# A change to a kernel

A Trainium2 kernel in raw Bass. Each change is traced through the code before it is run; then its result is given, and at the end why.

## The inputs

From the reference program:

~~~python
kernel_name = 'mk_gnn_preln_d1_gnn_r8_4bba0d'
~~~

The reference program's inputs, by name, type and shape:

~~~text
x: float32 [12500, 128]
src: int32 [400000]
dst: int32 [400000]
edge_attr_20: float32 [400000, 20]
edge_weight: float32 [400000]
L0_gnn_W_in2f: float32 [128, 128]
L0_gnn_W_f1: float32 [128, 20]
L0_gnn_b_f1: float32 [128]
L0_gnn_W_f2: float32 [128, 128]
L0_gnn_b_f2: float32 [128]
L0_gnn_W_o1: float32 [128, 128]
L0_gnn_b_o1: float32 [128]
L0_gnn_W_o2: float32 [128, 128]
L0_gnn_b_o2: float32 [128]
~~~

## The kernel

This version passes the check below. Parts that the changes do not touch are left out, as marked.

~~~python
import numpy as np
import concourse.bass as bass
from concourse import mybir
from contextlib import ExitStack
F32, BF16, I32, U16 = mybir.dt.float32, mybir.dt.bfloat16, mybir.dt.int32, mybir.dt.uint16
ALU = mybir.AluOpType
ACT = mybir.ActivationFunctionType
AX = mybir.AxisListType
LANES = 128
TILES_U = 4
UNIT = LANES * TILES_U
UNITS_P = 2
PAIR = UNIT * UNITS_P
TILES_P = TILES_U * UNITS_P
# ... lines 15 to 20 stand in the diff
NODE_G = 4
GROUP = NODE_G * NODE_P
H_TILES = 4
H_GROUP = H_TILES * LANES
# ... lines 25 to 27 left out
H_FROM = 28
# ... lines 29 to 32 left out
SIZES = [112, 112, 112, 112, 112, 80, 60, 40, 28, 16]
# ... lines 34 to 40 left out
BUFS = 3
SEG_LAG = 8
# ... lines 43 to 55 left out
class Count:
    def __init__(self, base, per_iter=0, i=None):
        self.base, self.per_iter, self.i = base, per_iter, i
    def value(self, times=1, plus=0):
        fixed = self.base * times + plus
        return fixed if self.i is None else self.i * (self.per_iter * times) + fixed
    def over(self, ways):
        return Count(self.base // ways, self.per_iter // ways, self.i)
def wait_for(eng, sem, at, times=1, plus=0):
    v = at.value(times, plus)
    if at.i is None and v <= 0:
        return
    eng.wait_ge(sem, v)
def build(nc, n_nodes, n_edges, n_real, F, R, t):
    n_units = n_edges // UNIT
    n_pairs = n_units // UNITS_P
    n_tiles = n_edges // LANES
    rounds = len(SIZES)
    starts = [sum(SIZES[:r]) for r in range(rounds + 1)]
    assert starts[rounds] == n_units and n_units % CHUNK == 0
    chunks = n_units // CHUNK
# ... lines 77 to 79 left out
    assert n_nodes <= n_pad and NODE_P == BUCKETS
# ... lines 81 to 84 left out
    h_full = n_nodes // LANES
    h_rest_rows = n_nodes - h_full * LANES
    assert h_rows >= n_nodes + WINDOW - 1
    x_chunks = [(0, 1), (1, H_AHEAD)] + [(g, min(g + 4, n_h)) for g in range(H_AHEAD, n_h, 4)]
# ... lines 89 to 94 stand in the diff
    fill_rows = CAP - FILLED
    zero_cols = fill_rows // LANES * ROW
    mid_step = CHUNK // 2
    first_item, first_sum = [0], [0]
    items_of = {}
    for r in range(rounds):
        some = TOGETHER[TILES_R[r]]
        per = BUCKETS // some
        for j in range(per):
            at = starts[r + 1] + SEG_LAG + (j * SIZES[r + 1] // per if r + 1 < rounds else j)
            items_of.setdefault(at, []).append((r, j))
        first_item.append(first_item[r] + per)
# ... lines 107 to 112 stand in the diff
    with ctx:
        def sb(name, shape, dt=F32, stack=ctx):
            return stack.enter_context(nc.sbuf_tensor(name, shape, dt))
        def ps(name, shape, dt=F32):
            return ctx.enter_context(nc.psum_tensor(name, shape, dt))
        def sem(name):
            return ctx.enter_context(nc.semaphore(name))
        ident = sb("ident", [LANES, LANES])
        ident_bf = sb("ident_bf", [LANES, LANES], BF16)
        before = sb("before", [LANES, LANES], BF16)
# ... lines 123 to 126 left out
        iota = sb("iota", [LANES, NODE_P])
        seed_row = sb("seed_row", [1, BUFS, BUCKETS])
        lane = sb("lane", [LANES, 1])
        eps = sb("eps", [LANES, 1])
# ... lines 131 to 136 stand in the diff
        bias_f2 = sb("bias_f2", [LANES, F])
        bias_o1 = sb("bias_o1", [F, 1])
        bias_gelu = sb("bias_gelu", [F, 1])
        bias_lin = sb("bias_lin", [F, 1])
        bias_o2 = sb("bias_o2", [NODE_P, F])
        last_row = sb("last_row", [LANES, rounds])
# ... lines 143 to 146 left out
        win_first = sb("win_first", [1, n_pairs], I32)
        win_limit = sb("win_limit", [1, n_pairs])
        win_row = sb("win_row", [LANES, n_pairs])
        win_i = sb("win_i", [LANES, n_pairs], I32)
# ... lines 151 to 156 left out
        src_i = sb("src_i", [LANES, r_tiles], I32)
        quot = sb("quot", [LANES, r_tiles], I32)
        same_l = sb("same_l", [LANES, 2, CHUNK])
        dst_i = sb("dst_i", [CHUNK, UNIT], I32)
# ... lines 161 to 167 stand in the diff
        act1 = sb("act1", [F, 2, UNIT])
        pick = sb("pick", [LANES, 2, UNIT], BF16)
        hg = sb("hg", [LANES, 2, TILES_U, F])
        msg = sb("msg", [LANES, RING, TILES_U, ROW])
# ... lines 172 to 181 left out
        with ExitStack() as ahead_only:
# ... lines 183 to 186 left out
            h_parts = sb("h_parts", [LANES, H_DEEP, H_TILES, PARTS, F], BF16, ahead_only)
        agg = sb("agg", [F, rows_l, NODE_P])
        seg = sb("seg", [LANES, SEGS, SLOT_T, ROW])
        seg_hot = sb("seg_hot", [LANES, SEGS, SLOT_T, NODE_P])
        x_out = sb("x_out", [NODE_P, DEEP, NODE_G, F])
# ... lines 192 to 197 stand in the diff
        p_z = ps("p_z", [LANES, BANK])
        p_w = [ps(f"p_w{v}", [LANES, TILES_U, F]) for v in range(2)]
        p_h = ps("p_h", [LANES, TILES_U, F])
        p_pos = ps("p_pos", [LANES, BANK])
        p_iota = ps("p_iota", [LANES, BANK])
        p_out = [p_z, p_pos]
# ... lines 204 to 216 left out
        s_zrow = sem("s_zrow")
        s_scaled = sem("s_scaled")
        s_red = sem("s_red")
        s_prep = sem("s_prep")
# ... lines 221 to 226 stand in the diff
        s_go = sem("s_go")
        s_e16 = [sem(f"s_e16{q}") for q in range(chunks)]
        s_reach, s_reach_ld = sem("s_reach"), sem("s_reach_ld")
        s_win_row = sem("s_win_row")
# ... lines 231 to 234 left out
        s_attr = [sem(f"s_attr{q}") for q in range(2)]
# ... lines 236 to 239 left out
        s_z, s_gelu, s_smu, s_w, s_pick, s_ph, s_hg, s_msg, s_key = (
            sem(n) for n in ("s_z", "s_gelu", "s_smu", "s_w", "s_pick", "s_ph", "s_hg", "s_msg", "s_key"))
# ... lines 242 to 244 left out
        g_ld, g_win, g_z, g_gelu, g_smu, g_w, g_ph, g_hg, g_msg, g_keyed, g_hot, g_seg, g_agg, g_clear = (
            sem(n) for n in ("g_ld", "g_win", "g_z", "g_gelu", "g_smu", "g_w", "g_ph", "g_hg", "g_msg", "g_keyed", "g_hot",
                             "g_seg", "g_agg", "g_clear"))
# ... lines 248 to 261 left out
        assert last_groups * NODE_G == last_rows
        def peel(rnd):
            return PEEL_FIRST if rnd == 0 else PEEL if rnd < LOOPED else SIZES[rnd] // BODY
        def h_ready(p):
            return min(n_h, H_AHEAD + max(0, p - H_LAND))
        def h_at(st, lag):
            at = st.c - H_FROM - lag
            if st.i is not None or st.rnd > 0 or at < 0 or at % 2:
                return None
            g = H_AHEAD + at // 2
# ... lines 272 to 278 left out
        class Item:
            def __init__(self, rnd, j, i=None, per=0):
                self.rnd, self.tiles, self.some = rnd, TILES_R[rnd], TOGETHER[TILES_R[rnd]]
                self.x = Count(first_item[rnd] + j, per, i)
# ... lines 283 to 286 left out
                self.n = Count(first_sum[rnd] + (j // 2 if pair else j), per // 2, i)
# ... lines 288 to 290 left out
        class Beat:
            def __init__(self, rnd, i, c):
                self.rnd, self.i, self.c = rnd, i, c
            def first(self, back):
                return starts[self.rnd] + self.c - back
            def has(self, back=0):
                return self.i is not None or 0 <= self.first(back) < n_units
            def at(self, back=0):
                return Count(self.first(back), BODY if self.i is not None else 0, self.i)
            def pair(self, back=0):
                return Count(self.first(back) // 2, BODY // 2 if self.i is not None else 0, self.i)
            def rnd_of(self, back=0):
                return self.rnd if self.first(back) >= starts[self.rnd] or self.i is not None else self.rnd - 1
            def opens(self, back=0):
# ... lines 305 to 310 stand in the diff
                return (self.c - back) % 2
            def ring(self, back=0):
                return (self.c - back) % RING
            def items(self, back=0):
                if self.i is None:
                    return [Item(r, j) for r, j in items_of.get(self.first(back), ())]
                return [Item(self.rnd - 1, self.c - SEG_LAG - back, self.i, BODY)] if self.rnd > 0 else []
            def group(self, back=0):
                g = self.first(back) - n_units - SEG_LAG
                return g if self.i is None and 0 <= g < n_groups else None
        def beats(eng, step, tail=True):
            for rnd in range(rounds):
                for c in range(BODY * peel(rnd)):
                    step(Beat(rnd, None, c))
                if peel(rnd) < SIZES[rnd] // BODY:
                    with eng.Fori(peel(rnd), SIZES[rnd] // BODY) as i:
                        for c in range(BODY):
                            step(Beat(rnd, i, c))
            for c in range(SEG_LAG + n_groups + TAIL_MORE if tail else 1):
                step(Beat(rounds, None, c))
# ... lines 331 to 339 left out
        def _(sp):
            def load_x(k):
                lo, hi = (g * H_TILES for g in x_chunks[k])
                if hi <= h_full:
                    sp.dma_start(x_all[:, lo:hi, :], x_view[:, lo:hi, :]).then_inc(s_x[k], 16)
                else:
# ... lines 346 to 352 stand in the diff
            sp.dma_start(bias_f2[:, :], t["biases"][0, 0, :].partition_broadcast(LANES)).then_inc(s_ld, 16)
            sp.dma_start(win_i[:, :], t["dst_first"][0, :].partition_broadcast(LANES)).then_inc(s_firsts, 16)
            sp.dma_start(unit_first[:, :], t["unit_first"]).then_inc(s_firsts, 16)
# ... lines 356 to 365 stand in the diff
                             h_parts[:, g % H_DEEP, :, :, :].rearrange("p n s f -> p n (s f)")).then_inc(s_hst[g % H_DEEP], 16)
            sp.wait_ge(s_pool, 5)
            sp.wait_ge(s_first, 16)
# ... lines 369 to 375 stand in the diff
                sp.sem_inc(s_carry, 1)
                sp.dma_start(ends[:, q, :], ends16[:, bass.ds(p.value() * PAIR, PAIR)].to_broadcast([LANES, PAIR])
                             ).then_inc(s_ends[q], 16)
                first = sp.value_load(win_first[0:1, bass.ds(p.value(), 1)], min_val=0, max_val=n_nodes - 1)
                if p.i is None:
                    ready = h_ready(p.base)
# ... lines 382 to 384 left out
                sp.sem_inc(s_carry, 1)
                sp.dma_start(win[:, q, :], h3[bass.ds(first, WINDOW), :]).then_inc(s_win[q], 16)
            def load_buckets(it):
                if it.x.i is None and it.x.base == first_item[it.rnd]:
# ... lines 389 to 393 left out
                sp.sem_inc(s_carry, 1)
                rows = bucket_rows[it.rnd % BUFS][bass.ds(it.bucket, it.some), 0:it.tiles * LANES, :]
                sp.dma_start(seg[:, it.slot, 0:it.some * it.tiles, :].rearrange("p (l n) f -> p l (n f)", l=it.some),
                             rows.rearrange("l (p n) f -> p l (n f)", n=it.tiles)).then_inc(s_segld[it.slot], 16)
# ... lines 398 to 403 stand in the diff
                    load_buckets(it)
                if st.i is None and st.rnd == chunks and st.c == 0:
                    sp.wait_ge(s_prep, PREPS * chunks)
                    for q in range(chunks):
# ... lines 408 to 410 left out
                if st.i is None and st.rnd == rounds - 2 and st.c % LOADS_EVERY == 0 and st.c // LOADS_EVERY < DEEP:
# ... lines 412 to 414 left out
            def node_loads(g, turn):
                deep, before = g % DEEP, turn * (n_groups // DEEP) + g // DEEP
                sp.wait_ge(s_out[deep], 48 * before)
                rows = slice(g * NODE_G, (g + 1) * NODE_G)
                for lo, hi in lots:
                    sp.dma_start(x_out[lo:hi, deep, :, :], x_rows[lo:hi, rows, :]).then_inc(s_xl[deep], 16)
# ... lines 421 to 424 left out
                for k in range(DEEP):
                    sp.wait_ge(s_out[k], 48 * turns * (n_groups // DEEP))
            beats(sp, step)
            all_stored(1)
# ... lines 429 to 438 stand in the diff
                all_stored(2)
            if_general(sp, everywhere)
# ... lines 441 to 446 stand in the diff
            pool.iota(lane[:, :], pattern=[[0, 1]], base=0, channel_multiplier=1,
                      allow_small_or_imprecise_dtypes=True)
            pool.iota(iota[:, :], pattern=[[1, NODE_P]], base=0, channel_multiplier=0,
                      allow_small_or_imprecise_dtypes=True)
            pool.iota(iota_bf[:, :], pattern=[[1, BUCKETS]], base=0, channel_multiplier=0,
                      allow_small_or_imprecise_dtypes=True)
            pool.iota(win_limit[:, :], pattern=[[H_GROUP, n_pairs]], base=H_GROUP * (H_AHEAD - H_LAND) - WINDOW, channel_multiplier=0,
                      allow_small_or_imprecise_dtypes=True)
            pool.iota(seed_row[:, :, :], pattern=[[buf_rows // SPACE, BUFS], [1, BUCKETS]], base=0, channel_multiplier=0,
# ... lines 456 to 459 left out
            for m in (ident, ident_bf):
                pool.affine_select(out=m[:, :], in_=m[:, :], compare_op=ALU.not_equal, fill=1.0, base=0,
                                   pattern=[[-1, LANES]], channel_multiplier=1).then_inc(s_pool, 1)
            pool.affine_select(out=before[:, :], in_=before[:, :], compare_op=ALU.is_gt, fill=0.0, base=0,
                               pattern=[[1, LANES]], channel_multiplier=-1).then_inc(s_pool2, 1)
            pool.affine_select(out=not_before[:, :], in_=not_before[:, :], compare_op=ALU.is_ge, fill=0.0, base=0,
                               pattern=[[-1, LANES]], channel_multiplier=1).then_inc(s_pool2, 1)
            pool.memset(attr[:, :, :], 1.0).then_inc(s_pool, 1)
            def scatter(n, slot, tiles=TILES_U):
# ... lines 469 to 471 left out
                pool.sem_inc(s_go, 1)
                for k in range(tiles):
                    pool.indirect_dma_start(out=sorted_rows[:, :],
                                            out_offset=bass.IndirectOffsetOnAxis(ap=row_idx[:, slot, k:k + 1], axis=0),
                                            in_=msg[:, slot, k, :], in_offset=None).then_inc(s_scat[slot], 16)
            def step(st):
# ... lines 478 to 484 left out
                if st.has(1):
                    n = st.at(1)
                    scatter(n, st.ring(1), TILES_U if n.i is not None else max(0, min(TILES_U, real_tiles - n.base * TILES_U)))
# ... lines 488 to 495 left out
            def everywhere():
                rows = seg[:, :, :, :].rearrange("p a b c -> p (a b c)").bitcast(BF16)[:, 0:TILES_U * PARTS * F].rearrange(
                    "p (k f) -> p k f", k=TILES_U)
                pool.wait_ge(s_seg, first_item[rounds])
                with pool.Fori(0, n_units) as u:
                    pool.wait_ge(g_ld, u * 32 + 32)
                    pool.sem_inc(s_go, 1)
                    for k in range(TILES_U):
                        pool.indirect_dma_start(out=rows[:, k, :], out_offset=None, in_=h3[:, :],
                                                in_offset=bass.IndirectOffsetOnAxis(ap=g_dst[:, k:k + 1], axis=0),
# ... lines 506 to 510 left out
        def _(act):
# ... lines 512 to 514 left out
            def cast_round(r):
# ... lines 516 to 518 left out
                act.copy(dst_u[:, :], dst_i[:, :]).then_inc(s_cast, 1)
            def store_round(r):
                act.wait_ge(s_cast, r + 1)
                act.dma_start(ends16[0, r * CHUNK * UNIT:(r + 1) * CHUNK * UNIT].rearrange("(p e) -> p e", e=UNIT), dst_u[:, :]
                              ).then_inc(s_e16[r], 16)
            def deviations(lo, hi):
                act.wait_ge(s_ag, hi)
                cols = slice(lo * H_TILES, hi * H_TILES)
                act.activation(rstd[:, cols], mean_var[:, cols, 1], ACT.Sqrt, bias=eps[:, :]).then_inc(s_sqrt, 1)
# ... lines 528 to 536 left out
            def transposed(g):
# ... lines 538 to 540 left out
                act.copy(hT[:, g % 2, :, :], p_seg[0][:, :].rearrange("p (k n) -> p k n", k=H_TILES)).then_inc(s_hTs, 1)
            def first_part(g):
# ... lines 543 to 545 left out
                act.copy(h_parts[:, g % H_DEEP, :, 0, :], p_seg[1][:, :].rearrange("p (k n) -> p k n", k=H_TILES)).then_inc(s_h0, 1)
            def second_part(g):
                act.wait_ge(s_hr, g + 1)
                act.copy(h_parts[:, g % H_DEEP, :, 1, :], h_rest[:, :, :]).then_inc(s_h1, 1)
            def store_h(g):
                act.wait_ge(s_h2, g + 1)
                act.dma_start(h3_view[:, g * H_TILES:(g + 1) * H_TILES, :],
                              h_parts[:, g % H_DEEP, :, :, :].rearrange("p n s f -> p n (s f)")).then_inc(s_hst[g % H_DEEP], 16)
# ... lines 554 to 566 stand in the diff
            transposed(1)
            first_part(0)
            second_part(0)
            transposed(2)
# ... lines 571 to 576 stand in the diff
            act.wait_ge(s_weight, 16)
            def gelu_of(n, v):
                wait_for(act, s_z, n, 1, 1)
                wait_for(act, s_smu, n, 1, -1)
                act.activation(gelu[:, v, :], p_z[:, :], ACT.Gelu, scale=SMU_S).then_inc(s_gelu, 1)
            def keys(n, slot, rnd):
                wait_for(act, s_scat[slot], n.over(RING), 16 * TILES_U)
                act.activation(msg[:, slot, :, F], node_p[:, bass.ds(n.value(TILES_U), TILES_U)], ACT.Copy,
                               bias=float(LANES * (rnd + 1))).then_inc(s_key, 1)
            def weigh(n, v):
                wait_for(act, s_ph, n, 1, 1)
                wait_for(act, s_msg, n, 1, -1)
                for k in range(TILES_U):
                    last = act.activation(hg[:, v, k, :], p_h[:, k, :], ACT.Copy, scale=weight[:, bass.ds(n.value(TILES_U, k), 1)])
                last.then_inc(s_hg, 1)
            def limits(n, slot, rnd):
                wait_for(act, s_idx, n, 1, 1 - RING)
                tiles = bass.ds(n.value(TILES_U), TILES_U)
                act.activation(place_max[:, slot, :], node_l[:, tiles], ACT.Identity, scale=float(SPACE), bias=last_row[:, rnd:rnd + 1])
                act.activation(start_at[:, slot, :], earlier[:, tiles], ACT.Copy).then_inc(s_limit, 1)
            def add_to_bias(n, v):
                if n.i is None and n.base == 0:
                    act.wait_ge(s_bank, 1)
                wait_for(act, s_msg, n, 1, -1)
                act.copy(p_w[v][:, :, :], bias_f2[:, :].unsqueeze(1).to_broadcast([LANES, TILES_U, F])).then_inc(s_bias, 1)
            def step(st):
                if st.has(0):
                    gelu_of(st.at(), st.v())
# ... lines 605 to 622 left out
                if st.has(0) and st.rnd == 0:
                    n = st.c if st.i is None else st.i * BODY + st.c
# ... lines 625 to 627 left out
                if st.has(0) and st.rnd == 1:
                    fill(2, st.c if st.i is None else st.i * BODY + st.c)
# ... lines 630 to 633 left out
                if st.has(1):
                    weigh(st.at(1), st.v(1))
                    keys(st.at(1), st.ring(1), st.rnd_of(1))
                if st.has(0):
                    if st.chunk() is not None:
                        act.wait_ge(s_prep, PREPS * (st.chunk() + 1))
                    if st.rnd == 0 and st.i is None and st.c == 0:
# ... lines 641 to 646 stand in the diff
                    node_stores(st.group(6), 0)
            def hidden_out(g, turn):
                b, n = g % 2, turn * n_groups + g
                act.wait_ge(s_u, n + 1)
# ... lines 651 to 655 left out
            def node_stores(g, turn):
                deep, n = g % DEEP, turn * n_groups + g
                act.wait_ge(s_of, n + 1)
                rows = slice(g * NODE_G, (g + 1) * NODE_G)
                for lo, hi in lots:
                    act.dma_start(out_rows[lo:hi, rows, :], x_out[lo:hi, deep, :, :]).then_inc(s_out[deep], 16)
                if g < last_groups:
                    act.dma_start(out_last[:, rows, :], x_out[full_lanes:full_lanes + 1, deep, :, :]).then_inc(s_out[deep], 16)
                else:
                    act.sem_inc(s_out[deep], 16)
            beats(act, step)
            def everywhere():
                with act.Fori(0, n_units) as u:
                    act.wait_ge(g_z, u + 1)
                    act.activation(gelu[:, 0, :], p_z[:, :], ACT.Gelu, scale=SMU_S).then_inc(g_gelu, 1)
                    act.wait_ge(g_ph, u + 1)
                    for k in range(TILES_U):
                        last = act.activation(hg[:, 0, k, :], p_h[:, k, :], ACT.Copy, scale=weight[:, bass.ds(u * TILES_U + k, 1)])
# ... lines 674 to 681 left out
        def _(dve):
            n_red = [0]
            def link(ins):
                ins.then_inc(s_red, 1)
                n_red[0] += 1
                dve.wait_ge(s_red, n_red[0])
# ... lines 688 to 699 left out
            def node_scale(lo, hi, n):
                dve.wait_ge(s_sqrt, n)
                cols = slice(lo * H_TILES, hi * H_TILES)
                dve.reciprocal(rstd[:, cols], rstd[:, cols]).then_inc(s_rstd, 1)
            def node_shift(lo, hi, n):
                dve.wait_ge(s_rstd, n)
                cols = slice(lo * H_TILES, hi * H_TILES)
                dve.scalar_tensor_tensor(shift[:, cols], mean_var[:, cols, 0], -1.0, rstd[:, cols], ALU.mult, ALU.mult
                                         ).then_inc(s_shift, 1)
            def rest_of_h(g):
# ... lines 710 to 712 left out
                dve.tensor_tensor(h_rest[:, :, :], p_seg[1][:, :].rearrange("p (k n) -> p k n", k=H_TILES),
                                  h_parts[:, g % H_DEEP, :, 0, :], ALU.subtract).then_inc(s_hr, 1)
            def third_part(g):
                dve.wait_ge(s_h1, g + 1)
                dve.tensor_tensor(h_parts[:, g % H_DEEP, :, 2, :], h_rest[:, :, :], h_parts[:, g % H_DEEP, :, 1, :], ALU.subtract).then_inc(s_h2, 1)
            def prepare(r, k):
                cols = slice(r * r_tiles, (r + 1) * r_tiles)
                left = src_i[:, :].bitcast(F32)
                inv = 1.0 / NODE_P
                tile_l = node_l[:, cols].rearrange("p (n k) -> p k n", k=TILES_U)
                tile_e = earlier[:, cols].rearrange("p (n k) -> p k n", k=TILES_U)
# ... lines 724 to 727 left out
                elif k == 1:
                    last = dve.scalar_tensor_tensor(left, quot[:, :], -float(NODE_P), src_i[:, :], ALU.mult, ALU.add)
                elif k == 2:
                    last = dve.tensor_scalar(earlier[:, cols], left, NODE_P - 0.5, None, ALU.is_gt)
                elif k == 3:
                    last = dve.scalar_tensor_tensor(node_l[:, cols], earlier[:, cols], -float(NODE_P), left, ALU.mult, ALU.add)
                elif k == 4:
                    last = dve.tensor_tensor(node_p[:, cols], quot[:, :], earlier[:, cols], ALU.add)
                elif k == 5:
                    dve.memset(tile_e[:, 0, :], 0.0)
                    last = dve.tensor_tensor(tile_e[:, 1, :], tile_l[:, 1, :], tile_l[:, 0, :], ALU.is_equal)
                elif k == 6:
                    dve.tensor_tensor(tile_e[:, 2, :], tile_l[:, 2, :], tile_l[:, 0, :], ALU.is_equal)
                    last = dve.tensor_tensor(same_l[:, 0, :], tile_l[:, 2, :], tile_l[:, 1, :], ALU.is_equal)
                elif k == 7:
                    dve.tensor_tensor(tile_e[:, 2, :], tile_e[:, 2, :], same_l[:, 0, :], ALU.add)
                    last = dve.tensor_tensor(tile_e[:, 3, :], tile_l[:, 3, :], tile_l[:, 0, :], ALU.is_equal)
                elif k == 8:
                    dve.tensor_tensor(same_l[:, 0, :], tile_l[:, 3, :], tile_l[:, 1, :], ALU.is_equal)
                    last = dve.tensor_tensor(same_l[:, 1, :], tile_l[:, 3, :], tile_l[:, 2, :], ALU.is_equal)
                elif k == 9:
                    last = dve.tensor_tensor(tile_e[:, 3, :], tile_e[:, 3, :], same_l[:, 0, :], ALU.add)
                elif k == 10:
                    dve.wait_ge(s_dst, 16 * (r + 1))
                    dve.tensor_tensor(tile_e[:, 3, :], tile_e[:, 3, :], same_l[:, 1, :], ALU.add)
                    last = dve.tensor_scalar(dst_off[:, :], dst_i[:, :], unit_low[:, r:r + 1], (WINDOW - 1) / 2, ALU.subtract, ALU.subtract)
# ... lines 754 to 759 stand in the diff
            dve.memset(eps[:, :], EPS)
            link(dve.memset(seeds[:, :, :], 0.0))
            for b in range(1, BUFS):
                dve.memset(seeds[32:33, b, :], float(b * buf_rows // SPACE))
            dve.wait_ge(s_firsts, 32)
            link(dve.tensor_copy(unit_low[:, :], unit_first[:, :]))
# ... lines 766 to 776 stand in the diff
            dve.tensor_scalar(w_o2[:, :], w_o2[:, :], SMU_W, None, ALU.mult).then_inc(s_scaled, 1)
# ... lines 778 to 783 stand in the diff
            dve.tensor_scalar(win_row[:, :], win_i[:, :], lane[:, :], None, ALU.add).then_inc(s_win_row, 1)
            link(dve.tensor_scalar(seed_row[:, :, :], seed_row[:, :, :], float(SPACE), (CAP + FILLED) / 2, ALU.mult, ALU.add))
            for r in range(rounds):
                last = dve.tensor_scalar(last_row[:, r:r + 1], lane[:, :], float(LANES * TILES_R[r] + r % BUFS * buf_rows), None, ALU.add)
            last.then_inc(s_last, 1)
            dve.wait_ge(s_first, 16)
            link(dve.tensor_scalar(win_limit[:, :], win_limit[:, :], float(H_GROUP * H_AHEAD - WINDOW), None, ALU.max))
            link(dve.tensor_tensor(win_limit[:, :], win_first[:, :], win_limit[:, :], ALU.subtract))
# ... lines 792 to 794 left out
            def smu(n, v):
                wait_for(dve, s_gelu, n, 1, 1)
                wait_for(dve, s_w, n, 1, -1)
                dve.scalar_tensor_tensor(act1[:, v, :], p_z[:, :], SMU_L, gelu[:, v, :], ALU.mult, ALU.add).then_inc(s_smu, 1)
            def pick_target(n, p, q, v):
                wait_for(dve, s_ph, n, 1, -1)
                dve.tensor_scalar(pick[:, v, :], ends[:, q, v * UNIT:(v + 1) * UNIT], win_row[:, bass.ds(p.value(), 1)], None,
                                  ALU.is_equal).then_inc(s_pick, 1)
            def bucket_of(n, slot):
                wait_for(dve, s_rank, n, 1, 2 - RING)
                dve.tensor_tensor(onehot[:, slot, :, :], p_iota[:, 0:BUCKETS].unsqueeze(1).to_broadcast([LANES, TILES_U, BUCKETS]),
                                  node_l[:, bass.ds(n.value(TILES_U), TILES_U)].unsqueeze(2).to_broadcast([LANES, TILES_U, BUCKETS]),
                                  ALU.is_equal).then_inc(s_hot, 1)
            def message(n, v, slot):
                wait_for(dve, s_hg, n, 1, 1)
                wait_for(dve, s_w, n, 1, 1)
                wait_for(dve, s_scat[slot], n.over(RING), 16 * TILES_U)
                dve.tensor_tensor(msg[:, slot, :, 0:F], p_w[v][:, :, :], hg[:, v, :, :], ALU.mult).then_inc(s_msg, 1)
            def places(n, v, slot, half):
# ... lines 814 to 820 left out
                if half:
                    last = dve.scalar_tensor_tensor(counts[:, rounds, :], p_pos[0:1, 0:BUCKETS], float(CAP - FILLED), seed_row[:, 0, :],
                                                    ALU.add, ALU.subtract)
                last.then_inc(s_place, 1)
            def row_numbers(n, v, slot):
                wait_for(dve, s_place, n, 1, 1)
                wait_for(dve, s_scat[slot], n.over(RING), 16 * TILES_U)
                dve.tensor_tensor(row_idx[:, slot, :], place[:, v, :], place_max[:, slot, :], ALU.min).then_inc(s_idx, 1)
            def totals(rnd):
                dve.wait_ge(s_total, rnd + 1)
                if rnd < BUFS:
                    dve.tensor_tensor(counts[:, rnd, :], p_pos[0:1, 0:BUCKETS], seed_row[:, rnd % BUFS, :], ALU.subtract).then_inc(s_count, 1)
                else:
                    dve.scalar_tensor_tensor(counts[:, rnd, :], p_pos[0:1, 0:BUCKETS],
                                             float((CAP + FILLED) // 2 + (CAP - FILLED) // 2 - LANES * TILES_R[rnd]),
                                             seed_row[:, rnd % BUFS, :], ALU.add, ALU.subtract).then_inc(s_count, 1)
            def bucket_hot(it):
                wait_for(dve, s_segld[it.slot], it.x.over(SEGS), 16, 16)
# ... lines 839 to 844 left out
            def gather_sum(it):
                wait_for(dve, s_seg, it.x, 1, 1)
                first = it.bucket - (it.wide - it.some)
                rows = agg[:, bass.ds(first, it.wide), :]
                new = p_seg[it.bank][:, 0:it.wide * NODE_P].rearrange("p (l n) -> p l n", n=NODE_P)
                if it.rnd == 0:
                    dve.tensor_copy(rows, new).then_inc(s_agg, 1)
                else:
                    dve.tensor_tensor(rows, rows, new, ALU.add).then_inc(s_agg, 1)
            def step(st):
                if st.has() and st.v() == 0:
                    wait_for(dve, s_ends[st.q()], st.pair().over(2), 16, 16)
                for it in st.items():
# ... lines 858 to 863 stand in the diff
                    bucket_of(st.at(), st.ring())
                if st.i is None and st.c == 1 and st.rnd >= 1:
                    totals(st.rnd - 1)
                if st.has(1):
                    places(st.at(1), st.v(1), st.ring(1), st.i is None and st.rnd == 0 and st.c == mid_step + 1)
# ... lines 869 to 871 left out
                if st.has(1):
                    row_numbers(st.at(1), st.v(1), st.ring(1))
                    message(st.at(1), st.v(1), st.ring(1))
# ... lines 875 to 888 left out
                if st.i is None and st.rnd == rounds and st.c == 2:
# ... lines 890 to 894 left out
            def check():
                most = (CAP - FILLED) / 2
                dve.wait_ge(s_count, rounds)
# ... lines 898 to 901 left out
                dve.tensor_reduce(reach[:, 3:4], counts[:, rounds, :], axis=AX.X, op=ALU.max, apply_absolute_value=True)
                link(dve.tensor_reduce(reach[:, 4:5], counts[:, BUFS:rounds, :].rearrange("p r l -> p (r l)"), axis=AX.X, op=ALU.max))
                dve.tensor_scalar(reach[:, 0:1], reach[:, 0:1], most, None, ALU.add)
                link(dve.tensor_scalar(reach[:, 1:2], reach[:, 1:2], most + 0.5 - WINDOW / 2, None, ALU.add))
                link(dve.tensor_reduce(reach[:, 5:6], reach[:, 0:5], axis=AX.X, op=ALU.max))
# ... lines 907 to 913 left out
            def output(g, turn):
                b, deep, n = g % 2, g % DEEP, turn * n_groups + g
                dve.wait_ge(s_om, n + 1)
                dve.wait_ge(s_xb, n + 1)
                dve.tensor_tensor(x_out[:, deep, :, :], p_out[b][0:NODE_P, :].rearrange("p (k n) -> p k n", k=NODE_G),
# ... lines 919 to 924 stand in the diff
                    dve.wait_ge(g_gelu, u + 1)
                    dve.scalar_tensor_tensor(act1[:, 0, :], p_z[:, :], SMU_L, gelu[:, 0, :], ALU.mult, ALU.add).then_inc(g_smu, 1)
                    dve.tensor_scalar(g_p1[:, :], node_p[:, bass.ds(u * TILES_U, TILES_U)], 1.0, None, ALU.add)
                    dve.wait_ge(g_w, u + 1)
# ... lines 929 to 931 left out
                    for l in range(BUCKETS):
                        dve.scalar_tensor_tensor(g_key[:, l % 2, :], node_l[:, bass.ds(u * TILES_U, TILES_U)], float(l), g_p1[:, :],
# ... lines 934 to 948 left out
        def _(pe):
# ... lines 950 to 969 left out
            for g in range(1, H_AHEAD):
                first_layer(g)
            pe.wait_ge(s_scaled, 1)
# ... lines 973 to 987 stand in the diff
                for k in range(TILES_U):
                    last = pe.matmul(p_w[v][:, k, :], act1[:, v, k * LANES:(k + 1) * LANES], w_f2[:, :],
                                     start=False, stop=(k == TILES_U - 1), skip_group_check=True)
                last.then_inc(s_w, 1)
            def targets(n, p, q, v):
                if v == 0:
                    wait_for(pe, s_win[q], p.over(2), 16, 16)
                wait_for(pe, s_pick, n, 1, 1)
                wait_for(pe, s_hg, n)
                for k in range(TILES_U):
                    for part in range(PARTS):
                        last = pe.matmul(p_h[:, k, :], pick[:, v, k * LANES:(k + 1) * LANES], win[:, q, part * F:(part + 1) * F],
                                         start=(part == 0), stop=(part == PARTS - 1))
# ... lines 1001 to 1021 left out
            def bucket_sum(it):
                wait_for(pe, s_segld[it.slot], it.x.over(SEGS), 16, 16)
# ... lines 1024 to 1032 left out
            def hidden(g, turn):
                b, n = g % 2, turn * n_groups + g
                if turn == 0:
                    pe.wait_ge(s_agg, first_sum[rounds - 1] + g + 1)
# ... lines 1037 to 1049 left out
            def step(st):
                if st.has():
                    filter1(st.at(), st.pair(), st.q(), st.v())
                for it in st.items(1):
                    bucket_sum(it)
                if st.has(1):
                    rank(st.at(1), st.ring(1), st.rnd_of(1), st.opens(1))
                    targets(st.at(1), st.pair(1), st.q(1), st.v(1))
                    filter2(st.at(1), st.v(1))
# ... lines 1059 to 1062 left out
                if st.i is None and st.rnd == rounds and st.c == 1:
                    pe.wait_ge(s_place, n_units)
                    counted((n_units - 1) % RING, rounds - 1).then_inc(s_total, 1)
# ... lines 1066 to 1069 left out
            beats(pe, step)
            def everywhere():
                rows = seg[:, :, :, :].rearrange("p a b c -> p (a b c)").bitcast(BF16)[:, 0:TILES_U * PARTS * F].rearrange(
                    "p (k f) -> p k f", k=TILES_U)
# ... lines 1074 to 1080 stand in the diff
                            last = pe.matmul(p_h[:, k, :], ident_bf[:, :], rows[:, k, part * F:(part + 1) * F],
                                             start=(part == 0), stop=(part == PARTS - 1))
                    last.then_inc(g_ph, 1)
                    pe.wait_ge(g_smu, u + 1)
# ... lines 1085 to 1096 left out
                pe.wait_ge(g_agg, n_units * BUCKETS)
# ... lines 1098 to 1103 left out
def kernel(**inputs):
    import concourse.bacc as bacc
    from concourse.bass_utils import run_bass_kernel_spmd as run
    x = np.asarray(inputs["x"])
    n_nodes, F = x.shape
    attr = np.asarray(inputs["edge_attr_20"])
    n_edges, R = attr.shape
    padded = -(-n_edges // (CHUNK * UNIT)) * (CHUNK * UNIT)
    def pad(a):
        out = np.zeros((padded,) + a.shape[1:], a.dtype)
        out[:n_edges] = a
        return out
    def col(a):
        return np.ascontiguousarray(a.reshape(-1, LANES).T)
    src, dst = pad(np.asarray(inputs["src"])), pad(np.asarray(inputs["dst"]))
    src[n_edges:] = np.arange(padded - n_edges) % n_nodes
    dst[n_edges:] = dst[n_edges - 1]
    g = {k[len("L0_gnn_"):]: np.asarray(v) for k, v in inputs.items() if k.startswith("L0_gnn_")}
# ... lines 1122 to 1127 stand in the diff
        "src_col": col(src),
        "dst_col": col(dst),
        "weight_col": col(pad(np.asarray(inputs["edge_weight"]))),
        "w_inT": np.ascontiguousarray(g["W_in2f"].T),
        "w_f1T": np.ascontiguousarray(g["W_f1"].T),
        "w_f2T": np.ascontiguousarray(g["W_f2"].T),
        "w_o1T": np.ascontiguousarray(g["W_o1"].T),
        "w_o2T": np.ascontiguousarray(g["W_o2"].T),
        "b_f1": g["b_f1"].reshape(1, F),
        "biases": np.concatenate([g["b_f2"], g["b_o1"], g["b_o2"]]).reshape(1, 3, F),
    }
    nc = bacc.Bacc("TRN2", target_bir_lowering=False, num_devices=1)
    t = {k: nc.dram_tensor(f"in_{k}", a.shape, mybir.dt.from_np(a.dtype), kind="ExternalInput").ap()
         for k, a in arrays.items()}
    t["out"] = nc.dram_tensor("out", (n_nodes, F), F32, kind="ExternalOutput").ap()
    build(nc, n_nodes, padded, n_edges, F, R, t)
    r = run(nc, [{f"in_{k}": a for k, a in arrays.items()}], core_ids=[0])
    return r.results[0]["out"]
~~~

## The check

Each version is built for the chip and then run in the instruction-level simulator with its race detector on. The run must end, and the outputs must be finite and agree with the reference within bounds. A version can fail by a data race, a semaphore race, a deadlock, NaN or inf, wrong values, a read of memory that it has not written, or a refusal by the build. The simulator fills memory that was never written with NaN and refuses most reads of bytes that still belong to an earlier tile. The race detector takes semaphore waits and drains, with what follows from them, as order. Queue order serves between TensorE's matmuls and transposes, except in the row-tile case below; on another engine it does not order a compute instruction's write after an earlier compute instruction's read, whatever the distance. It also counts as data races, when nothing orders them, two engines on one PSUM bank and 32-partition quadrant, reads included; two matmuls from different row tiles of one tiling mode into one bank and quadrant; and two Pool instructions in which different Q7 cores both read or both write the same 16 partitions, the cores being counted from each operand's start partition. A wait on an engine's compute instruction covers its earlier compute instructions. Most reads of SBUF or PSUM bytes last written under another tensor's name are refused, padding included.

## Change 1, to the kernel above

~~~diff
--- before.py
+++ after.py
@@ -15,6 +15,8 @@
 BODY = 4
 DEEP = 7
 PARTS = 3
+QUAD = 4
+LEAD = 2
 WINDOW = LANES
 BANK = 512
 NODE_P = 112
@@ -89,6 +91,9 @@
     chunk_of = [next(k for k, (lo, hi) in enumerate(x_chunks) if lo <= g < hi) for g in range(n_h)]
     r_tiles = CHUNK * TILES_U
     real_tiles = -(-n_real // LANES)
+    n_quads = n_units // QUAD
+    assert n_units % QUAD == 0 and 2 * PARTS * R + PARTS <= LANES
+    split_rows = QUAD * R
     PREPS = 12
     ROW = F + 1
     buf_rows = BUCKETS * SPACE
@@ -107,6 +112,7 @@
         first_sum.append(first_sum[r] + (per // 2 if some == 1 else per))
     h3 = nc.dram_tensor("h3", [h_rows, PARTS * F], BF16, kind="Internal")
     ends16 = nc.dram_tensor("ends16", [1, n_edges], U16, kind="Internal")
+    attr3 = nc.dram_tensor("attr3", [n_pairs * PARTS * R, PAIR], BF16, kind="Internal")
     reach_dram = nc.dram_tensor("reach_dram", [chunks, CHUNK], F32, kind="Internal")
     sorted_rows = nc.dram_tensor("sorted_rows", [BUFS * buf_rows, ROW], F32, kind="Internal")
     ctx = ExitStack()
@@ -131,6 +137,10 @@
         zero_rows = sb("zero_rows", [LANES, zero_cols])
         w_in = sb("w_in", [F, F])
         w_f1 = sb("w_f1", [LANES, F])
+        w_rest = sb("w_rest", [R + 1, F])
+        w_part = sb("w_part", [R + 1, PARTS, F], BF16)
+        w_z = sb("w_z", [LANES, F], BF16)
+        w_z3 = sb("w_z3", [LANES // 2, F], BF16)
         w_f2 = sb("w_f2", [F, F])
         w_o1 = sb("w_o1", [F, F])
         w_o2 = sb("w_o2", [F, F])
@@ -161,7 +171,10 @@
         dst_u = sb("dst_u", [CHUNK, UNIT], U16)
         dst_off = sb("dst_off", [CHUNK, UNIT])
         counts = sb("counts", [1, rounds + 1, BUCKETS])
-        attr = sb("attr", [LANES, 2, PAIR])
+        attr = sb("attr", [LANES, 2, PAIR], BF16)
+        raw = sb("raw", [split_rows, UNIT])
+        rest = sb("rest", [split_rows, UNIT])
+        part = sb("part", [split_rows, PARTS, UNIT], BF16)
         ends = sb("ends", [LANES, 2, PAIR], U16)
         win = sb("win", [LANES, 2, PARTS * F], BF16)
         gelu = sb("gelu", [F, 2, UNIT])
@@ -192,6 +205,7 @@
         hid_gelu = gelu[:, :, 0:GROUP]
         hid = act1[:, :, 0:GROUP]
         hid_lin = hg[:, :, :, :].rearrange("p b k f -> p b (k f)")[:, :, 0:GROUP]
+        g_attr = gelu[:, 1, :]
         g_dst = sb("g_dst", [LANES, TILES_U], I32)
         g_p1 = sb("g_p1", [LANES, TILES_U])
         g_key = sb("g_key", [LANES, 2, TILES_U])
@@ -221,6 +235,10 @@
         s_cast = sem("s_cast")
         s_bank, s_bias = sem("s_bank"), sem("s_bias")
         s_limit, s_last = sem("s_limit"), sem("s_last")
+        s_raw, s_part1, s_rest, s_part2, s_part3, s_w3 = (
+            sem(n) for n in ("s_raw", "s_part1", "s_rest", "s_part2", "s_part3", "s_w3"))
+        s_written = sem("s_written")
+        s_wz, s_wpart, s_wzero = sem("s_wz"), sem("s_wpart"), sem("s_wzero")
         s_st, s_ag, s_sqrt, s_rstd, s_shift = sem("s_st"), sem("s_ag"), sem("s_sqrt"), sem("s_rstd"), sem("s_shift")
         s_carry_a = sem("s_carry_a")
         s_carry = sem("s_carry")
@@ -305,6 +323,11 @@
                 return self.i is None and self.has(back) and self.first(back) in starts
             def chunk(self, back=0):
                 return self.first(back) // CHUNK if self.i is None and self.has(back) and self.first(back) % CHUNK == 0 else None
+            def quad(self, phase, back=0):
+                if self.c % QUAD != phase or self.rnd >= rounds:
+                    return None
+                at = Count((starts[self.rnd] + self.c) // QUAD + LEAD - back, BODY // QUAD if self.i is not None else 0, self.i)
+                return at if self.i is not None or at.base < n_quads else None
             def q(self, back=0):
                 return (self.c - back) // 2 % 2
             def v(self, back=0):
@@ -346,7 +369,19 @@
                     sp.wait_ge(s_xpad, 1)
                     sp.dma_start(x_all[:, lo:h_full, :], x_view[:, lo:h_full, :]).then_inc(s_x[k], 16)
                     sp.dma_start(x_all[0:h_rest_rows, h_full, :], t["x"][h_full * LANES:n_nodes, :]).then_inc(s_x[k], 16)
+            def load_raw(q):
+                wait_for(sp, s_rest, q)
+                sp.sem_inc(s_carry, 1)
+                sp.dma_start(raw[:, :], t["attr_quad"][bass.ds(q.value() * split_rows, split_rows), :]).then_inc(s_raw, 16)
+            def store_parts(q):
+                wait_for(sp, s_part3, q, 1, 1)
+                sp.sem_inc(s_carry, 1)
+                for k in range(QUAD):
+                    rows = attr3[bass.ds(q.value(QUAD // UNITS_P * PARTS * R, k // UNITS_P * PARTS * R), PARTS * R),
+                                 k % UNITS_P * UNIT:(k % UNITS_P + 1) * UNIT]
+                    sp.dma_start(rows.rearrange("(a r) e -> r a e", r=R), part[k * R:(k + 1) * R, :, :]).then_inc(s_written, 16)
             load_x(0)
+            load_raw(Count(0))
             sp.dma_start(win_first[:, :], t["dst_first"]).then_inc(s_first, 16)
             sp.dma_start(w_in[:, :], t["w_inT"]).then_inc(s_ld, 16)
             load_x(1)
@@ -356,10 +391,19 @@
             sp.wait_ge(s_pool, 1)
             sp.dma_start(w_f1[0:R, :], t["w_f1T"]).then_inc(s_ld, 16)
             sp.dma_start(w_f1[R:R + 1, :], t["b_f1"]).then_inc(s_ld, 16)
+            load_raw(Count(1))
             for dst, src in ((w_f2[:, :], t["w_f2T"]), (w_o1[:, :], t["w_o1T"]), (w_o2[:, :], t["w_o2T"]),
                              (bias_o1[:, :], t["biases"][0, 1, :].unsqueeze(1)),
                              (bias_o2[:, :], t["biases"][0, 2, :].partition_broadcast(NODE_P))):
                 sp.dma_start(dst, src).then_inc(s_ld, 16)
+            sp.wait_ge(s_wpart, 1)
+            sp.wait_ge(s_wzero, 1)
+            for k in range(2 * PARTS):
+                sp.dma_start(w_z[k * R:(k + 1) * R, :], w_part[0:R, k // PARTS, :]).then_inc(s_wz, 16)
+            for k in range(PARTS):
+                sp.dma_start(w_z3[k * R:(k + 1) * R, :], w_part[0:R, 2, :]).then_inc(s_wz, 16)
+                sp.dma_start(w_z[2 * PARTS * R + k:2 * PARTS * R + k + 1, :], w_part[R:R + 1, k, :]).then_inc(s_wz, 16)
+            store_parts(Count(0))
             for g in range(H_AHEAD):
                 sp.wait_ge(s_h2, g + 1)
                 sp.dma_start(h3_view[:, g * H_TILES:(g + 1) * H_TILES, :],
@@ -369,7 +413,14 @@
             def load_pair(p, q):
                 wait_for(sp, s_z, p, 2, -2)
                 sp.sem_inc(s_carry, 1)
-                sp.dma_start(attr[0:R, q, :], t["attrT"][:, bass.ds(p.value() * PAIR, PAIR)]).then_inc(s_attr[q], 16)
+                if p.i is None and p.base % 2 == 0:
+                    sp.wait_ge(s_written, 16 * QUAD * (p.base // 2 + 1))
+                elif p.i is not None and p.base % 2 == 0:
+                    wait_for(sp, s_written, p.over(2), 16 * QUAD, 16 * QUAD)
+                    sp.sem_inc(s_carry, 1)
+                for twin in range(2):
+                    sp.dma_start(attr[twin * PARTS * R:(twin + 1) * PARTS * R, q, :],
+                                 attr3[bass.ds(p.value(PARTS * R), PARTS * R), :]).then_inc(s_attr[q], 16)
                 if p.i is None and 2 * p.base % CHUNK == 0:
                     sp.wait_ge(s_e16[2 * p.base // CHUNK], 16)
                 wait_for(sp, s_pick, p, 2, -2)
@@ -398,6 +449,10 @@
             def step(st):
                 if st.has() and st.v() == 0:
                     load_pair(st.pair(), st.q())
+                if st.quad(1, 1) is not None:
+                    store_parts(st.quad(1, 1))
+                if st.quad(1) is not None:
+                    load_raw(st.quad(1))
                 if st.rnd == 0 and st.i is None and st.c % 2 and st.c // 2 + 2 < len(x_chunks):
                     load_x(st.c // 2 + 2)
                 for it in st.items(-1):
@@ -429,10 +484,11 @@
             def everywhere():
                 sp.wait_ge(s_z, n_units)
                 sp.wait_ge(s_ph, n_units)
+                sp.wait_ge(g_clear, 1)
                 with sp.Fori(0, n_units) as u:
                     sp.wait_ge(g_msg, u)
                     sp.sem_inc(s_carry, 1)
-                    sp.dma_start(attr[0:R, 0, 0:UNIT], t["attrT"][:, bass.ds(u * UNIT, UNIT)]).then_inc(g_ld, 16)
+                    sp.dma_start(g_attr[0:R, :], t["attrT"][:, bass.ds(u * UNIT, UNIT)]).then_inc(g_ld, 16)
                     sp.dma_start(g_dst[:, :], t["dst_col"][:, bass.ds(u * TILES_U, TILES_U)]).then_inc(g_ld, 16)
                 for g in range(n_groups):
                     node_loads(g, 1)
@@ -441,6 +497,8 @@
         @block.gpsimd
         def _(pool):
             pool.memset(w_f1[:, :], 0.0).then_inc(s_pool, 1)
+            pool.memset(w_z[:, :], 0.0)
+            pool.memset(w_z3[:, :], 0.0).then_inc(s_wzero, 1)
             pool.memset(before[:, :], 1.0)
             pool.memset(not_before[:, :], 1.0)
             pool.memset(step_rows[:, :], float(SPACE))
@@ -554,13 +612,22 @@
             def fill(b, bucket):
                 rows = sorted_rows[bass.ds(b * buf_rows + bucket * SPACE + FILLED, fill_rows), :]
                 act.dma_start(rows.rearrange("(p n) f -> p (n f)", p=LANES), zero_rows[:, :]).then_inc(s_zero[b], 16)
+            def part_one(q):
+                wait_for(act, s_raw, q, 16, 16)
+                wait_for(act, s_written, q, 16 * QUAD)
+                act.copy(part[:, 0, :], raw[:, :]).then_inc(s_part1, 1)
+            def part_two(q):
+                wait_for(act, s_rest, q, 1, 1)
+                act.copy(part[:, 1, :], rest[:, :]).then_inc(s_part2, 1)
             load_round(0)
             act.dma_start(weight[:, 0:r_tiles], t["weight_col"][:, 0:r_tiles]).then_inc(s_weight, 16)
             cast_round(0)
             store_round(0)
             act.dma_start(weight[:, r_tiles:n_tiles], t["weight_col"][:, r_tiles:n_tiles]).then_inc(s_weights, 16)
+            part_one(Count(0))
             deviations(0, H_AHEAD)
             normalize(0)
+            part_two(Count(0))
             normalize(1)
             transposed(0)
             normalize(2)
@@ -571,6 +638,8 @@
             for g in range(1, H_AHEAD):
                 first_part(g)
                 second_part(g)
+            part_one(Count(1))
+            part_two(Count(1))
             act.wait_ge(s_prep, PREPS)
             load_round(1)
             act.wait_ge(s_zrow, 1)
@@ -641,6 +710,10 @@
                         act.wait_ge(s_last, 1)
                     limits(st.at(), st.ring(), st.rnd)
                     add_to_bias(st.at(), st.v())
+                if st.quad(0) is not None:
+                    part_one(st.quad(0))
+                if st.quad(1) is not None:
+                    part_two(st.quad(1))
                 if st.group(2) is not None:
                     hidden_out(st.group(2), 0)
                 if st.group(6) is not None:
@@ -754,6 +827,13 @@
                 else:
                     last = dve.tensor_reduce(unit_reach[:, r:r + 1], dst_off[:, :], axis=AX.X, op=ALU.max, apply_absolute_value=True)
                 last.then_inc(s_prep, 1)
+            def part_rest(q):
+                wait_for(dve, s_part1, q, 1, 1)
+                wait_for(dve, s_part3, q)
+                dve.tensor_tensor(rest[:, :], raw[:, :], part[:, 0, :], ALU.subtract).then_inc(s_rest, 1)
+            def part_three(q):
+                wait_for(dve, s_part2, q, 1, 1)
+                dve.tensor_tensor(part[:, 2, :], rest[:, :], part[:, 1, :], ALU.subtract).then_inc(s_part3, 1)
             dve.memset(zero_rows[:, :], 0.0).then_inc(s_zrow, 1)
             dve.memset(x_all[h_rest_rows // 32 * 32:, h_full, :], 0.0)
             dve.memset(x_all[:, h_full + 1:, :], 0.0).then_inc(s_xpad, 1)
@@ -766,11 +846,19 @@
             for g in range(H_AHEAD):
                 node_stats(g)
                 node_moments(g)
+            part_rest(Count(0))
             node_scale(0, H_AHEAD, 1)
             node_shift(0, H_AHEAD, 1)
             for k in range(PREPS):
                 prepare(0, k)
             dve.wait_ge(s_ld, 16 * N_LD)
+            part_three(Count(0))
+            dve.tensor_copy(w_rest[:, :], w_f1[0:R + 1, :]).then_inc(s_w3, 1)
+            dve.wait_ge(s_w3, 1)
+            for k in range(PARTS - 1):
+                link(dve.tensor_copy(w_part[:, k, :], w_rest[:, :]))
+                link(dve.tensor_tensor(w_rest[:, :], w_rest[:, :], w_part[:, k, :], ALU.subtract))
+            dve.tensor_copy(w_part[:, PARTS - 1, :], w_rest[:, :]).then_inc(s_wpart, 1)
             dve.tensor_scalar(bias_gelu[:, :], bias_o1[:, :], SMU_S, None, ALU.mult)
             dve.tensor_scalar(bias_lin[:, :], bias_o1[:, :], SMU_L, None, ALU.mult)
             dve.tensor_scalar(w_f2[:, :], w_f2[:, :], SMU_W, None, ALU.mult)
@@ -778,6 +866,8 @@
             for g in range(H_AHEAD):
                 rest_of_h(g)
                 third_part(g)
+            part_rest(Count(1))
+            part_three(Count(1))
             dve.wait_ge(s_pool, 4)
             dve.tensor_copy(p_iota[:, 0:NODE_P], iota[:, :]).then_inc(s_iota, 1)
             dve.tensor_copy(seeds[0:1, :, :], iota_bf[0:1, :].unsqueeze(1).to_broadcast([1, BUFS, BUCKETS])).then_inc(s_seeds, 1)
@@ -858,6 +948,10 @@
                     bucket_hot(it)
                 if st.chunk() is not None:
                     dve.wait_ge(s_prep, PREPS * (st.chunk() + 1))
+                if st.quad(1) is not None:
+                    part_rest(st.quad(1))
+                if st.quad(2) is not None:
+                    part_three(st.quad(2))
                 if st.has():
                     smu(st.at(), st.v())
                     pick_target(st.at(), st.pair(), st.q(), st.v())
@@ -919,6 +1013,7 @@
                                   x_out[:, deep, :, :], ALU.add).then_inc(s_of, 1)
             beats(dve, step)
             def everywhere():
+                dve.memset(g_attr[:, :], 1.0)
                 dve.memset(agg[:, :, :], 0.0).then_inc(g_clear, 1)
                 dve.wait_ge(g_clear, 1)
                 with dve.Fori(0, n_units) as u:
@@ -973,15 +1068,18 @@
             pe.wait_ge(s_pool2, 2)
             pe.wait_ge(s_seeds, 1)
             pe.wait_ge(s_pool, 5)
+            pe.wait_ge(s_wz, 16 * 4 * PARTS)
             for v in range(2):
                 for k in range(TILES_U):
                     last = pe.matmul(p_w[v][:, k, :], ident[:, :], bias_f2[:, :], start=(k == 0), stop=(k == TILES_U - 1))
             last.then_inc(s_bank, 1)
             def filter1(n, p, q, v):
                 if v == 0:
-                    wait_for(pe, s_attr[q], p.over(2), 16, 16)
+                    wait_for(pe, s_attr[q], p.over(2), 32, 32)
                 wait_for(pe, s_smu, n)
-                pe.matmul(p_z[:, :], w_f1[:, :], attr[:, q, v * UNIT:(v + 1) * UNIT], start=True, stop=True).then_inc(s_z, 1)
+                cols = slice(v * UNIT, (v + 1) * UNIT)
+                pe.matmul(p_z[:, :], w_z[:, :], attr[:, q, cols], start=True, stop=False)
+                pe.matmul(p_z[:, :], w_z3[:, :], attr[0:LANES // 2, q, cols], start=False, stop=True).then_inc(s_z, 1)
             def filter2(n, v):
                 wait_for(pe, s_smu, n, 1, 1)
                 wait_for(pe, s_bias, n, 1, 1)
@@ -1074,7 +1172,7 @@
                 pe.wait_ge(g_clear, 1)
                 with pe.Fori(0, n_units) as u:
                     pe.wait_ge(g_ld, u * 32 + 32)
-                    pe.matmul(p_z[:, :], w_f1[:, :], attr[:, 0, 0:UNIT], start=True, stop=True).then_inc(g_z, 1)
+                    pe.matmul(p_z[:, :], w_f1[:, :], g_attr[:, :], start=True, stop=True).then_inc(g_z, 1)
                     pe.wait_ge(g_win, u * (16 * TILES_U) + 16 * TILES_U)
                     for k in range(TILES_U):
                         for part in range(PARTS):
@@ -1122,6 +1220,7 @@
     arrays = {
         "x": np.ascontiguousarray(x),
         "attrT": np.ascontiguousarray(pad(attr).T),
+        "attr_quad": np.ascontiguousarray(pad(attr).reshape(-1, UNIT, R).transpose(0, 2, 1)).reshape(-1, UNIT),
         "dst_unit": dst.reshape(-1, UNIT),
         "dst_first": np.ascontiguousarray(dst[::PAIR].reshape(1, -1)),
         "unit_first": np.ascontiguousarray(np.repeat(dst[::PAIR], UNITS_P).reshape(-1, CHUNK).T),
~~~

### Trace

1. The hunks, in order.
   - Constants QUAD=4 and LEAD=2; n_quads, split_rows=QUAD*R, and the assertion 2*PARTS*R+PARTS <= LANES.
   - DRAM `attr3`; SBUF `w_rest`, `w_part`, `w_z`, `w_z3`, `raw`, `rest`, `part`. `attr` becomes BF16, and `g_attr` is a view of `gelu`.
   - Ten semaphores: s_raw, s_part1, s_rest, s_part2, s_part3, s_w3, s_written, s_wz, s_wpart, s_wzero.
   - `Beat.quad`.
   - SP: load_raw, store_parts, the w_z loads, two attr loads per pair, g_attr in the general path.
   - Pool: two memsets.
   - ACT: part_one and part_two.
   - DVE: part_rest, part_three, the weight split, the g_attr memset.
   - PE: an s_wz wait, filter1 as two matmuls, 32 per s_attr step.
   - Host: `attr_quad`.

2. Shapes. The name edge_attr_20 suggests R=20; the assertion demands 6R+3 <= 128, and 123 fits. split_rows is 80. SIZES sum to 784, so n_units=784, n_pairs=392, n_quads=196. Every size is a multiple of 4, so all round starts are too.

3. Algebra. `w_z` rows k*20 for k=0..5 hold w_part 0 three times, then w_part 1 three times. `attr` rows 0..59 and 60..119 hold the same three attribute parts. `w_z3` pairs w_part 2 with rows 0..59; its rows 60..63 are zero. Rows 120..122 of `w_z` hold the bias parts against ones left by `pool.memset(attr[:, :, :], 1.0)`. Rows 123..127 are zero. All nine products and the bias are present, so the values match close to fp32.

4. Layout. `attr_quad` row is unit*R + r. Quad q reads rows 80q..80q+79. store_parts sends unit k to attr3 rows 120q + 60*(k//2), columns 512*(k%2), as a*20+r. Pair p=2q+k//2 reads rows 60p..60p+59. These agree. The last quad, 195, ends at row 23520 = 392*60.

5. Weight set-up. DVE waits `s_ld` for N_LD loads before copying w_f1[0:R+1]. The s_w3 wait and `link` order the splits; the last copy raises s_wpart. Pool zeroes w_z, then w_z3, with s_wzero on the second, which covers the first. SP waits for both. DMAs on s_wz number 6+3+3=12, so 192 = 16*4*PARTS, as PE awaits. All three w_part planes and all rows of w_z and w_z3 are written before being read.

6. Operand legality. PE reads bf16 from SBUF at start partition 0, N=512, into one fp32 bank. The second matmul has K=64 at row 0, the first K=128 at row 0. Are these different row tiles of one mode? They differ in mode and share rows from 0, so the stated collision does not arise. The Trainium skill says matmuls complete in program order, and that first_mm clears bits and the next matmul accumulates; start=True then start=False gives that. Nothing enters p_z between them. ACT and DVE operands start at partition 0; offsets of 20 occur only in DMAs.

7. Prologue progress.
   - SP issues load_raw(0), x chunks 0 and 1, and the small loads, then blocks in load_raw(1) on s_rest >= 1.
   - DVE reaches part_rest(0) after node_stats, which needs those two chunks, and needs s_part1 from ACT, which follows cast_round(0).
   - DVE needs s_part2 for part_three(0); ACT part_two(0) follows normalize(0), fed by node_scale and node_shift, earlier on DVE.
   - s_wpart then lets SP store quad 0.
   - ACT part_one(1) needs s_raw 32 and s_written 64, both issued by SP before its s_h2 waits. DVE part_rest(1) follows. No cycle appears.

8. Steady counts. For beat 4j+c: load_raw(j+2) and store_parts(j+1) at SP c=1; part_one(j+2) at ACT c=0; part_two(j+2) at ACT c=1; part_rest(j+2) at DVE c=1; part_three(j+2) at DVE c=2. With j=0, ACT beat 0 waits s_raw 48 and s_written 128, which SP issues at beat 1. Is this circular? SP beat 0 needs prologue results; store_parts(1) needs s_part3 2 and load_raw(2) needs s_rest 2, both from the prologue. It clears.

9. Middle trip, j=30. ACT at beat 120 waits after gelu, weigh, keys, limits and bias. SP must finish beat 120: load_pair(60) waits s_z 118 and s_pick 118, and s_written 64*31, stored at beat 117. Of ACT, DVE at 120 and PE at 121 need gelu(120), weigh(119), limits(119) and the bias copy of 120, already done. The wait lines of the bucket load for beat 121 are left out. DVE performs bucket_hot before part_rest, which helps. SP then reaches store_parts(31), whose s_part3 32 came from DVE beat 118. No printed line closes a cycle.

10. The h pipeline: could SP at 4j wait for an h group made by ACT after 4j? H_LAND's value is left out; original gelu already depended on SP's attr loads, so ACT could not run far past SP. This cannot be settled further and stays a small risk.

11. Last trip. quad returns None when base >= 196. At beat 4*193 the last part_one is quad 195; at beat 4*194+1 the last store is 195. Loops have c=0..3 and per-iteration step 1. A looped last round would overrun, but items in loops assume one bucket per beat, so loops fit only the 112-sized rounds; LOOPED itself is left out.

12. Races on raw, rest, part.
   - raw rewrite waits s_rest q, which follows s_part1, so both readers of q-1 are done.
   - part[:,0] waits s_written 64q; store_parts(q-1) itself waited for s_part3, covering DVE reads.
   - part[:,2] is ordered through s_part2 from ACT, which had waited s_written.
   - rest rewrite waits s_part3 q, which follows part_two(q-1) through s_part2.

13. Semaphore mixing. Could quad j+1's store increments satisfy the wait for quad j? store_parts(j+1) needs part_one(j+1), which waits 64*(j+1), all of quad j. So no. s_raw is equally serial. s_attr rises 32 per pair, and pair p+2 waits s_z 2p+2. The odd pair omits the s_written wait, but SP's preceding even pair waited for the same quad.

14. attr reuse: s_z sits on the second matmul, whose wait also covers the first. `sp.wait_ge(s_pool, 5)` precedes the loads; attr's memset raises s_pool last of the printed increments.

15. General path: g_attr memset follows DVE `output` waits on s_om, which follow PE's use of hid and so the last gelu reads. SP and PE wait g_clear. Row R is one, other padding meets zero weights. g_msg u orders reloads after PE's read.

16. Space per partition: w_rest 512, w_part 768, w_z and w_z3 512, raw 2048, rest 2048, part 3072, less 4096 from attr, with F=128: +4864 bytes. The total cannot be formed from printed lines. Ten more semaphores also cannot be totalled.

17. Weighing. No certain fault was found. The riskiest new access is ACT's `part[:, 0, :]` rewrite, waiting on an SP beat one later than its own; it is closed by `wait_for(act, s_written, q, 16 * QUAD)` together with SP needing only ACT work already done. Remaining doubt: SBUF space, then a hidden wait cycle. The forecast is a pass.

Verdict before the run: it passes the check (chance of passing: 77 in 100).

### Result

The version passed the check. It also gave the right result on a Trainium2 chip.

## Why change 1 passed

A near version deadlocked:

~~~text
DeadlockException: Deadlock detected!
simulate(): machine quiescent with 5 timeline(s) still parked — deadlock:
  Core 0: SP waits for an instruction of its own.
  The program has branches, so an instruction said to be still to come may never run.
  Core 0: SP is stuck at I-7395 (DMACopy, kernel.py:422): s_written (Sem138) is 12480 and must be >= 12544. SP I-7474 (DMACopy, kernel.py:382) would add 16, but comes 42 instructions after this wait, on the same engine; 3 more instructions would add to it.
[cut]
~~~

From that version to this one:

~~~diff
--- before.py
+++ after.py
@@ -328,5 +328,5 @@
                     return None
                 at = Count((starts[self.rnd] + self.c) // QUAD + LEAD - back, BODY // QUAD if self.i is not None else 0, self.i)
-                return at if self.i is not None or at.base + back < n_quads else None
+                return at if self.i is not None or at.base < n_quads else None
             def q(self, back=0):
                 return (self.c - back) // 2 % 2
@@ -450,9 +450,8 @@
                 if st.has() and st.v() == 0:
                     load_pair(st.pair(), st.q())
+                if st.quad(1, 1) is not None:
+                    store_parts(st.quad(1, 1))
                 if st.quad(1) is not None:
-                    store_parts(st.quad(1, 1))
                     load_raw(st.quad(1))
-                if st.i is None and st.rnd == rounds and st.c == 1:
-                    store_parts(Count(n_quads - 1))
                 if st.rnd == 0 and st.i is None and st.c % 2 and st.c // 2 + 2 < len(x_chunks):
                     load_x(st.c // 2 + 2)
~~~

The easiest place to break is the last quad. SP both writes the parts (`store_parts`) and waits for them in `load_pair`, so every store must stand earlier on SP than the wait for it. The 784 units give 196 quads. Quad 195 feeds pairs 390 and 391, and pair 390 is loaded at beat 780 after `sp.wait_ge(s_written, 16 * QUAD * (p.base // 2 + 1))`, that is 64*196 = 12544.

In this version `at.base < n_quads` tests the quad actually stored. At beat 777 `st.quad(1, 1)` is 194+2-1 = 195, so `store_parts` runs three beats before the wait, while `st.quad(1)` would be 196 and is None, so no 197th quad is loaded.

The near version tested `at.base + back < n_quads` and kept the store under the prefetch's guard, `if st.quad(1) is not None:`. At beat 777 the tested value is 196, so the last store before beat 780 was quad 194 and s_written stopped at 195*64 = 12480. `store_parts(Count(n_quads - 1))` stood at `st.rnd == rounds and st.c == 1`, beat 785. The message shows this: 12480, needing 12544, with the four adding DMAs later on the same engine. The deciding rule is in the code and message: one engine's stream cannot pass a wait that only its own later instructions satisfy.

The trace in hindsight. Step 11 decided it: it puts the last store, quad 195, at beat 4*194+1 = 777. It did not set this against the reader at beat 780; step 9's middle trip, with the store at 117 for a wait at 120, gives the same three-beat lead. Recounts agree: 784 units, 196 quads, 12 weight DMAs for 192, 4864 added bytes.

Step 10 rested on H_LAND and step 16 on totals that cannot be formed; the pass settles that space, semaphores and the h pipeline held in this run. Step 11's remark on looped rounds rested on the left-out LOOPED. Step 15 used left-out lines of the general path, and the pass shown does not say whether that path ran.

To carry over. When one queue both stores staged data and later waits for it, run the last block by hand: its store must be issued before the first wait that needs it. When store and prefetch share a lead, test each guard against its own block index.
